# A change to a kernel

A Trainium2 kernel in Tile for eight cores. Each change is traced through the code before it is run; then its result is given, and at the end why.

## The inputs

From the reference program:

~~~python
kernel_name = 'mk_conv_seq_d2_conv_nchw256_r2_9fb0ec'
_drawn_inputs = setup_float32
def setup_float32(seed: int=0):
    np.random.seed(seed)
    _w = jnp.asarray
    def _rec_inputs():
        import jax
        import jax.numpy as jnp
        _gk = jax.random.key(0)
        x = 7.22e-05 + 1 * jax.random.normal(jax.random.fold_in(_gk, 1), (8, 128, 32, 32), jnp.float32)
        return x
    x = _rec_inputs()
    def _L0_conv_setup():
        import jax, jax.numpy as jnp
        import numpy as np
        C = 128
        C_BAR = C // 8
        key = jax.random.key(0)
        ks = jax.random.split(key, 8)
        B, H, W = (8, 32, 32)
        s = lambda fan_in: 1.0 / np.sqrt(fan_in)
        x = jax.random.normal(ks[0], (B, C, H, W), dtype=jnp.float32)
        Wf = jax.random.normal(ks[1], (C_BAR, C), dtype=jnp.float32) * s(C)
        bf = jax.random.normal(ks[2], (C_BAR,), dtype=jnp.float32) * 0.01
        Wg = jax.random.normal(ks[3], (C_BAR, C), dtype=jnp.float32) * s(C)
        bg = jax.random.normal(ks[4], (C_BAR,), dtype=jnp.float32) * 0.01
        Wh = jax.random.normal(ks[5], (C, C), dtype=jnp.float32) * s(C)
        bh = jax.random.normal(ks[6], (C,), dtype=jnp.float32) * 0.01
        gamma = jnp.full((1,), 0.5, dtype=jnp.float32)
        return {'x': x, 'Wf': Wf, 'bf': bf, 'Wg': Wg, 'bg': bg, 'Wh': Wh, 'bh': bh, 'gamma': gamma}
    _L0_conv_all = _L0_conv_setup()
    _L0_conv_in = {k: v for k, v in _L0_conv_all.items() if k in ('Wf', 'bf', 'Wg', 'bg', 'Wh', 'bh', 'gamma')}
    del _L0_conv_all
    def _L1_conv_setup():
        import jax, jax.numpy as jnp
        import numpy as np
        NUM_GROUPS = 32
        NUM_FEATURES = 128
        EPS = 1e-05
        key = jax.random.key(0)
        x = jax.random.normal(key, (32, NUM_FEATURES, 32, 32), dtype=jnp.float32)
        gamma = jnp.ones((NUM_FEATURES,), jnp.float32)
        beta = jnp.zeros((NUM_FEATURES,), jnp.float32)
        return {'x': x, 'gamma': gamma, 'beta': beta}
    _L1_conv_all = _L1_conv_setup()
    _L1_conv_in = {k: v for k, v in _L1_conv_all.items() if k in ('gamma', 'beta')}
    del _L1_conv_all
    return {'x': x, 'L0_conv_Wf': _L0_conv_in['Wf'], 'L0_conv_bf': _L0_conv_in['bf'], 'L0_conv_Wg': _L0_conv_in['Wg'], 'L0_conv_bg': _L0_conv_in['bg'], 'L0_conv_Wh': _L0_conv_in['Wh'], 'L0_conv_bh': _L0_conv_in['bh'], 'L0_conv_gamma': _L0_conv_in['gamma'], 'L1_conv_gamma': _L1_conv_in['gamma'], 'L1_conv_beta': _L1_conv_in['beta']}
def setup_float32(seed=0):
    import zlib
    import numpy as np
    out = dict(_drawn_inputs(seed))
    spreads = {'L1_conv_gamma': (1.0, 0.2), 'L1_conv_beta': (0.0, 0.1)}
    factors = {'L0_conv_bf': 5.102, 'L0_conv_bg': 8.0, 'L0_conv_bh': 3.777}
    for name, (base, spread) in spreads.items():
        noise = np.random.default_rng([zlib.crc32(name.encode()), seed]).standard_normal(out[name].shape)
        drawn = base * np.exp(spread * noise) if base else spread * noise
        out[name] = jnp.asarray(drawn.astype(out[name].dtype))
    for name, factor in factors.items():
        out[name] = (out[name] * factor).astype(out[name].dtype)
    return out
def setup_inputs():
    return {k: jnp.asarray(v).astype(jnp.bfloat16) for k, v in setup_float32(0).items()}
~~~

## The kernel

This version passes the check below.

~~~python
from concourse import mybir
from concourse.masks import make_identity
from concourse.libnrt import ArmIdentity
from concourse.kernels.custom_comms.operand import get_peer_info
F32 = mybir.dt.float32
BF16 = mybir.dt.bfloat16
F16 = mybir.dt.float16
I32 = mybir.dt.int32
U32 = mybir.dt.uint32
U16 = mybir.dt.uint16
ALU = mybir.AluOpType
AF = mybir.ActivationFunctionType
AX = mybir.AxisListType
NB, C, N = 8, 128, 1024
CB = 16
NCH = 8
GROUPS = [list(range(8))]
CHIP_NODE = 128
Z_LO, Z_HI = 1e-25, 1e25
def input_shard_spec():
    return {"x": (("core_a", "core_b", "hbm"), None, None, None)}
def _routes():
    pa = {}
    for k in range(CHIP_NODE):
        arm = ArmIdentity(k, n=CHIP_NODE)
        pa[arm.logical] = arm.pa
    routes = {}
    for src, p in pa.items():
        routes[src] = get_peer_info(p, pa[src - src % 8])
    counts = {
        sum(bin(routes[base + r].peer_dma_mask).count("1") for r in range(1, 8))
        for base in range(0, CHIP_NODE, 8)
    }
    assert len(counts) == 1
    return routes, counts.pop()
def kernel(tc, ins, outs):
    nc = tc.nc
    out = outs[0]
    x = ins["x"][0].rearrange("c h w -> c (h w)")
    outv = out.rearrange("b c h w -> c b (h w)")
    routes, arrivals = _routes()
    with (
        tc.manual_schedule(),
        tc.sbuf_pool(name="const", bufs=1) as cp,
        tc.sbuf_pool(name="work", bufs=1) as wp,
        tc.sbuf_pool(name="p", bufs=4) as pp,
        tc.sbuf_pool(name="small", bufs=3) as sp,
        tc.psum_pool(name="ps_1", bufs=1) as ps1,
    ):
        x_sb = wp.tile([C, N], BF16, name="x_sb")
        wf = cp.tile([CB, C], BF16, name="wf")
        wg = cp.tile([CB, C], BF16, name="wg")
        wh = cp.tile([C, C], BF16, name="wh")
        bf = cp.tile([CB, 1], BF16, name="bf")
        bhB = cp.tile([C, C], BF16, name="bhB")
        gam = cp.tile([C, 1], BF16, name="gam")
        g1 = cp.tile([C, 1], BF16, name="g1")
        b1 = cp.tile([C, 1], BF16, name="b1")
        g1f = cp.tile([C, 1], F32, name="g1f")
        b1f = cp.tile([C, 1], F32, name="b1f")
        warm = cp.tile([C, 512], BF16, name="warm")
        ident = cp.tile([C, C], BF16, name="ident")
        onesf = cp.tile([C, C], F32, name="onesf")
        A = cp.tile([C, C], BF16, name="A")
        bv = cp.tile([C, 1], F32, name="bv")
        whT = cp.tile([C, C], BF16, name="whT")
        gamf = cp.tile([C, 1], F32, name="gamf")
        gbh = cp.tile([C, C], F32, name="gbh")
        ident16 = cp.tile([C, C], F16, name="ident16")
        iota3 = cp.tile([C, 3, C], U16, name="iota3")
        v = wp.tile([C, N], BF16, name="v")
        hT = wp.tile([C, NCH, C], F32, name="hT")
        yT = wp.tile([C, NCH, C + 1], BF16, name="yT")
        y_bf = wp.tile([C, N], BF16, name="y_bf")
        y_all = wp.tile([C, NB, N], BF16, name="y_all")
        cs_all = wp.tile([C, NB, 66], F32, name="cs_all")
        cs = wp.tile([C, 66], F32, name="cs")
        zs = wp.tile([C, NCH], F32, name="zs")
        z2 = wp.tile([C, 2], F32, name="z2")
        nc.vector.memset(warm[:], 0.0)
        nc.gpsimd.dma_start(out=bf[:], in_=ins["L0_conv_bf"][:].unsqueeze(1))
        nc.sync.dma_start(out=wf[:], in_=ins["L0_conv_Wf"][:, :])
        nc.scalar.dma_start(out=wg[:], in_=ins["L0_conv_Wg"][:, :])
        nc.sync.dma_start(out=x_sb[:, 0:512], in_=x[:, 0:512])
        nc.scalar.dma_start(out=x_sb[:, 512:1024], in_=x[:, 512:1024])
        nc.sync.dma_start(out=wh[:], in_=ins["L0_conv_Wh"][:, :])
        nc.sync.dma_start(out=bhB[:], in_=ins["L0_conv_bh"][:].unsqueeze(0).to_broadcast([C, C]))
        nc.scalar.dma_start(out=gam[:], in_=ins["L0_conv_gamma"][:].unsqueeze(0).to_broadcast([C, 1]))
        nc.scalar.preload_act_table_set("natural_log_exp_and_others")
        make_identity(nc, ident[:])
        onesb = cp.tile([C, C], BF16, name="onesb")
        nc.vector.memset(onesb[:], 1.0)
        nc.vector.memset(yT[:, :, C : C + 1], 1.0)
        pid = nc.partition_id()
        def keep_warm(o, n, cols=128):
            for _ in range(n):
                nc.tensor.matmul(o[:, 0:cols], lhsT=warm[:, 0:C], rhs=warm[:, 0:cols], start=True, stop=True)
        with tc.psum_pool(name="ps_st", bufs=1) as st:
            pA = st.tile([C, 512], F32, name="pA")
            pB = st.tile([C, 512], F32, name="pB")
            pV0 = st.tile([C, 512], F32, name="pV0")
            pV1 = st.tile([C, 512], F32, name="pV1")
            keep_warm(pV1, 2, 512)
            keep_warm(pV1, 1)
            nc.tensor.matmul(pA[:, 0:C], lhsT=wf[:], rhs=wg[:], start=True, stop=True)
            nc.tensor.matmul(pB[:, 0:1], lhsT=wg[:], rhs=bf[:], start=True, stop=True)
            nc.vector.tensor_copy(out=A[:], in_=pA[:, 0:C])
            nc.vector.tensor_copy(out=bv[:], in_=pB[:, 0:1])
            keep_warm(pV1, 3)
            nc.tensor.matmul(pV0[:, 0:128], lhsT=A[:], rhs=x_sb[:, 0:128], start=True, stop=True)
            nc.vector.tensor_scalar(out=v[:, 0:128], in0=pV0[:, 0:128], scalar1=bv[:, 0:1], scalar2=None, op0=ALU.add)
            nc.tensor.matmul(pV1[:, 0:384], lhsT=A[:], rhs=x_sb[:, 128:512], start=True, stop=True)
            nc.scalar.activation(v[:, 128:512], pV1[:, 0:384], AF.Identity, bias=bv[:, 0:1])
            pW = st.tile([C, 1024], BF16, name="pA")
            nc.tensor.transpose(pW[:, 0:C], wh[:], ident[:])
            nc.vector.tensor_copy(out=whT[:], in_=pW[:, 0:C])
            s0 = [ps1.tile([C, 512], F32, name=f"hp{h}") for h in range(2)]
            for h in range(2):
                nc.tensor.matmul(s0[h][:], lhsT=v[:, 0:128], rhs=x_sb[:, h * 512 : h * 512 + 512], start=True, stop=True)
            nc.vector.tensor_copy(out=gamf[:], in_=gam[:])
            nc.vector.tensor_scalar(out=gbh[:], in0=bhB[:], scalar1=gamf[:, 0:1], scalar2=None, op0=ALU.mult)
            nc.vector.tensor_copy(out=ident16[:], in_=ident[:])
            nc.vector.memset(onesf[:], 1.0)
        with tc.psum_pool(name="ps_s", bufs=2, reuse_waits="tile") as pss:
            def scores(i):
                s = pss.tile([C, 1024], F32, name="s")
                for h in range(2):
                    sl = slice(h * 512, h * 512 + 512)
                    nc.tensor.matmul(s[:, sl], lhsT=v[:, i * 128 : i * 128 + 128], rhs=x_sb[:, sl], start=True, stop=True)
                return s
            def values(q):
                hp = ps1.tile([C, 4, C], F32, name=f"hp{q}")
                for k in range(4):
                    i = q * 4 + k
                    nc.tensor.matmul(hp[:, k, :], lhsT=x_sb[:, i * 128 : i * 128 + 128], rhs=whT[:], start=(k == 0), stop=(k == 3), skip_group_check=True)
                return hp
            def keep_values(q, hp, lo=0, hi=4):
                n = hi - lo
                nc.vector.scalar_tensor_tensor(out=hT[:, q * 4 + lo : q * 4 + hi, :], in0=hp[:, lo:hi, :], scalar=gamf[:, 0:1], in1=gbh[:].unsqueeze(1).to_broadcast([C, n, C]), op0=ALU.mult, op1=ALU.add)
            def residual(b):
                y = ps1.tile([C, 4, C], F32, name=("yTa", "yTb")[b])
                for k in range(4):
                    j = b * 4 + k
                    nc.tensor.matmul(y[:, k, :], lhsT=x_sb[:, j * 128 : j * 128 + 128], rhs=ident[:], start=(k == 0), stop=False, skip_group_check=True)
                return y
            def probs(i, s, safe):
                P = pp.tile([C, N], BF16, name="P")
                if safe:
                    nm = sp.tile([C, 1], F32, name="nm")
                    nc.vector.tensor_reduce(out=nm[:], in_=s[:], axis=AX.X, op=ALU.max, negate=True)
                    nc.scalar.activation(P[:], s[:], AF.Exp, bias=nm[:, 0:1], accum_out=zs[:, i : i + 1])
                elif isinstance(s, list):
                    for h in range(2):
                        nc.scalar.activation(P[:, h * 512 : h * 512 + 512], s[h][:], AF.Exp, accum_out=z2[:, h : h + 1])
                    nc.vector.tensor_tensor(out=zs[:, i : i + 1], in0=z2[:, 0:1], in1=z2[:, 1:2], op=ALU.add)
                else:
                    nc.scalar.activation(P[:], s[:], AF.Exp, accum_out=zs[:, i : i + 1])
                return P
            def scaled(i):
                rr = sp.tile([C, 1], F32, name="rr")
                nc.vector.reciprocal(rr[:], zs[:, i : i + 1])
                hn = sp.tile([C, C], BF16, name="hn")
                nc.vector.tensor_scalar(out=hn[:], in0=hT[:, i, :], scalar1=rr[:, 0:1], scalar2=None, op0=ALU.mult)
                return hn
            def mix(i, P, hn, ys):
                for j in range(NCH):
                    nc.tensor.matmul(ys[j // 4][:, j % 4, :], lhsT=P[:, j * 128 : j * 128 + 128], rhs=hn[:], start=False, stop=(i == NCH - 1), skip_group_check=True)
            def finish(ys, check=False):
                ysq = wp.tile([C, NCH, C], BF16, name="ysq")
                if check:
                    lo = wp.tile([C, NCH], F32, name="lo")
                    cnt = wp.tile([C, 1], F32, name="cnt")
                    nc.vector.tensor_scalar(out=lo[:], in0=zs[:], scalar1=Z_LO, scalar2=None, op0=ALU.is_ge)
                    nc.vector.scalar_tensor_tensor(out=lo[:], in0=zs[:], scalar=Z_HI, in1=lo[:], op0=ALU.is_le, op1=ALU.mult, accum_out=cnt[:])
                for k in (0, 2):
                    nc.vector.tensor_copy(out=yT[:, k : k + 2, 0:C], in_=ys[0][:, k : k + 2, :])
                    nc.scalar.copy(yT[:, 4 + k : 6 + k, 0:C], ys[1][:, k : k + 2, :])
                for eng, k in ((nc.gpsimd, 0), (nc.vector, 2), (nc.vector, 4)):
                    eng.tensor_tensor(out=ysq[:, k : k + 2, :], in0=yT[:, k : k + 2, 0:C], in1=yT[:, k : k + 2, 0:C], op=ALU.mult)
                nc.scalar.activation(ysq[:, 6:8, :], yT[:, 6:8, 0:C], AF.Square)
                G = pss.tile([C, 1024], F32, name="s")
                sqb = ps1.tile([C, 512], F32, name="hp0")
                for j in (0, 1, 4, 5, 2, 3, 6, 7):
                    nc.tensor.matmul(G[:, 0 : C + 1], lhsT=yT[:, j, 0:C], rhs=yT[:, j, :], start=(j == 0), stop=(j == 7))
                order = (2, 3, 0, 1, 6, 7, 4, 5)
                for j in order:
                    nc.tensor.matmul(sqb[:, 0:C], lhsT=onesb[:], rhs=ysq[:, j, :], start=(j == order[0]), stop=(j == order[-1]), skip_group_check=True)
                    nc.tensor.matmul(sqb[:, C : C + 1], lhsT=ysq[:, j, :], rhs=onesb[:, 0:1], start=False, stop=(j == order[-1]), skip_group_check=True)
                if check:
                    fl = ps1.tile([C, 512], F32, name="hp1")
                    nc.tensor.matmul(fl[0:1, 0:1], lhsT=onesf[:, 0:1], rhs=cnt[:], start=True, stop=True)
                tp = [ps1.tile([C, 1024], BF16, name=n) for n in ("yTa", "yTb")]
                for j in range(NCH):
                    nc.tensor.transpose(tp[j // 4][:, (j % 4) * 128 : (j % 4) * 128 + 128], yT[:, j, 0:C], ident[:])
                r = wp.tile([C, C + 1], F32, name="r")
                st_ = wp.tile([C, 2], F32, name="st_")
                nc.vector.tensor_scalar(out=st_[:, 0:1], in0=G[:, C : C + 1], scalar1=1.0 / 4096.0, scalar2=None, op0=ALU.mult)
                nc.scalar.activation(r[:], sqb[:, 0 : C + 1], AF.Ln)
                nc.vector.tensor_scalar(out=st_[:, 1:2], in0=sqb[:, C : C + 1], scalar1=1.0 / 4096.0, scalar2=1e-5 / 4.0, op0=ALU.mult, op1=ALU.add)
                if check:
                    nc.scalar.copy(flag[:], fl[0:1, 0:1])
                    keep_warm(ps1.tile([C, 512], F32, name="hp1"), 6)
                nc.scalar.activation(r[:], r[:], AF.Exp, scale=-0.5)
                nc.scalar.activation(y_bf[:, 0:512], tp[0][:, 0:512], AF.Copy, scale=g1f[:, 0:1])
                hilo = cs[:, 64:66].bitcast(BF16).rearrange("p (t h) -> p t h", h=2)
                nc.vector.tensor_copy(out=hilo[:, :, 0], in_=st_[:])
                nc.vector.tensor_tensor(out=hilo[:, :, 1], in0=st_[:], in1=hilo[:, :, 0], op=ALU.subtract)
                nc.vector.tensor_scalar(out=r[:], in0=r[:], scalar1=1e12, scalar2=None, op0=ALU.min)
                nc.vector.scalar_tensor_tensor(out=cs[:, 0:64].bitcast(F16), in0=G[:, 0:C], scalar=r[:, C : C + 1], in1=r[:, 0:C], op0=ALU.mult, op1=ALU.mult)
                nc.vector.tensor_scalar(out=y_bf[:, 512:1024], in0=tp[1][:, 0:512], scalar1=g1f[:, 0:1], scalar2=None, op0=ALU.mult)
            Ps = [probs(0, s0, False)]
            s_tiles = {1: scores(1), 2: scores(2)}
            pV2 = ps1.tile([C, 512], F32, name="yTb")
            nc.tensor.matmul(pV2[:], lhsT=A[:], rhs=x_sb[:, 512:1024], start=True, stop=True)
            def keep_v2(lo, hi):
                nc.vector.tensor_scalar(out=v[:, 512 + lo : 512 + hi], in0=pV2[:, lo:hi], scalar1=bv[:, 0:1], scalar2=None, op0=ALU.add)
            hp0 = values(0)
            hp1 = values(1)
            ya = residual(0)
            keep_v2(0, 256)
            keep_values(0, hp0, 0, 2)
            Ps.append(probs(1, s_tiles.pop(1), False))
            hn = scaled(0)
            keep_v2(256, 512)
            hn1 = scaled(1)
            s_tiles[3] = scores(3)
            ys = [ya, residual(1)]
            mix(0, Ps[0], hn, ys)
            hn = hn1
            keep_values(0, hp0, 2, 4)
            keep_values(1, hp1)
            with tc.collective(replica_groups=GROUPS, shared_outs=[cs_all[:], y_all[:]], sems=2) as cc:
                nc.gpsimd.iota(iota3[:], pattern=[[0, 3], [1, C]], base=0, channel_multiplier=0)
                nc.gpsimd.dma_start(out=g1[:], in_=ins["L1_conv_gamma"][:].unsqueeze(1))
                nc.gpsimd.dma_start(out=b1[:], in_=ins["L1_conv_beta"][:].unsqueeze(1))
                nc.gpsimd.tensor_copy(out=g1f[:], in_=g1[:])
                nc.gpsimd.tensor_copy(out=b1f[:], in_=b1[:])
                for i in range(1, NCH):
                    if i + 1 < NCH:
                        Ps.append(probs(i + 1, s_tiles.pop(i + 1), False))
                    if i + 3 < NCH:
                        s_tiles[i + 3] = scores(i + 3)
                    if i > 1:
                        hn = scaled(i)
                    mix(i, Ps[i], hn, ys)
                flag = wp.tile([1, 1], I32, name="flag")
                finish(ys, check=True)
                good = nc.values_load(flag[0:1, 0:1], min_val=0, max_val=C * NCH)
                with tc.If(good < C * NCH):
                    ys = [residual(0), residual(1)]
                    for i in range(NCH):
                        s = scores(i)
                        P = probs(i, s, True)
                        hn = scaled(i)
                        mix(i, P, hn, ys)
                    finish(ys)
                for arm in tc.SwitchCoreId([mybir.EngineType.Pool], n=CHIP_NODE):
                    r = arm.logical % 8
                    to = routes[arm.logical]
                    how = dict(pid=to.peer_pid, routing_id=to.peer_routing_id, dma_engine_mask=to.peer_dma_mask)
                    if r == 0:
                        cc.wait_entry_barrier(synchronizes=[])
                    else:
                        cc.remote_dma(cs_all[:, r, :], cs[:], remote_sem=cc.sems[0], **how)
                        for h in (0, 512):
                            cc.remote_dma(y_all[:, r, h : h + 512], y_bf[:, h : h + 512], remote_sem=cc.sems[1], **how)
                with tc.If(pid == 0):
                    CC = pss.tile([C, 1024], F32, name="s")
                    nc.vector.tensor_copy(out=cs_all[:, 0, 64:66], in_=cs[:, 64:66])
                    nc.tensor.matmul(CC[:, 0:C], lhsT=ident16[:], rhs=cs[:, 0:64].bitcast(F16), start=True, stop=False)
                    wps = ps1.tile([C, 512], F32, name="hp0")
                    keep_warm(wps, 10)
                    cc.wait_inc(cc.sems[0], arrivals, acquire=[cs_all[:, 1:NB, :]])
                    cc.wait_inc(cc.sems[1], 2 * arrivals, acquire=[y_all[:, 1:NB, :]])
                    for b in range(1, NB):
                        nc.tensor.matmul(CC[:, 0:C], lhsT=ident16[:], rhs=cs_all[:, b, 0:64].bitcast(F16), start=False, stop=(b == NB - 1))
                    na = wp.tile([C, C], F32, name="na")
                    nc.vector.tensor_scalar(out=na[:].bitcast(I32), in0=CC[:, 0:C].bitcast(I32), scalar1=-2147483648, scalar2=None, op0=ALU.bitwise_or)
                    m8 = wp.tile([C, 8], F32, name="m8")
                    nc.vector.max(out=m8[:], in_=na[:])
                    ix = wp.tile([C, 8], U16, name="ix")
                    nc.vector.max_index(out=ix[:], in_max=m8[:], in_values=na[:])
                    oh = wp.tile([C, 3, C], BF16, name="oh")
                    nc.vector.tensor_tensor(out=oh[:], in0=iota3[:], in1=ix[:, 1:4].unsqueeze(2).to_broadcast([C, 3, C]), op=ALU.is_equal)
                    MT = pss.tile([C, 1024], F32, name="s")
                    nc.tensor.matmul(MT[:, 0:C], lhsT=ident[:], rhs=ident[:], start=True, stop=False)
                    for k in range(3):
                        nc.tensor.matmul(MT[:, 0:C], lhsT=oh[:, k, :], rhs=ident[:], start=False, stop=(k == 2))
                    MTs = wp.tile([C, C], BF16, name="MTs")
                    nc.vector.tensor_copy(out=MTs[:], in_=MT[:, 0:C])
                    gs = pss.tile([C, 1024], F32, name="s")
                    hl = cs_all[:, :, 64:66].bitcast(BF16).rearrange("p b (t h) -> p t b h", h=2)
                    for h in range(2):
                        nc.tensor.matmul(gs[:, 0:16], lhsT=MTs[:], rhs=hl[:, :, :, h], start=(h == 0), stop=(h == 1))
                    var = wp.tile([C, NB], F32, name="var")
                    nm1 = wp.tile([C, NB], F32, name="nm1")
                    rstd = wp.tile([C, NB], F32, name="rstd")
                    d0 = wp.tile([C, 1], F32, name="d0")
                    d = wp.tile([C, NB], F32, name="d")
                    nc.scalar.activation(var[:], gs[:, 0:8], AF.Square)
                    nc.vector.tensor_tensor(out=var[:], in0=gs[:, 8:16], in1=var[:], op=ALU.subtract)
                    nc.vector.tensor_scalar(out=nm1[:], in0=gs[:, 0:8], scalar1=g1f[:, 0:1], scalar2=-1.0, op0=ALU.mult, op1=ALU.mult)
                    nc.scalar.activation(var[:], var[:], AF.Ln)
                    nc.scalar.activation(rstd[:], var[:], AF.Exp, scale=-0.5)
                    nc.vector.tensor_scalar(out=d0[:], in0=nm1[:, 0:1], scalar1=rstd[:, 0:1], scalar2=b1f[:, 0:1], op0=ALU.mult, op1=ALU.add)
                    nc.gpsimd.tensor_tensor(out=d[:], in0=nm1[:], in1=rstd[:], op=ALU.mult)
                    nc.gpsimd.tensor_scalar(out=d[:], in0=d[:], scalar1=b1f[:, 0:1], scalar2=None, op0=ALU.add)
                    o_sb = wp.tile([C, NB, N], BF16, name="o_sb")
                    pieces = [(0, 0, 512), (0, 512, 1024)] + [(b, 0, N) for b in range(1, NB)]
                    for k, (b, lo_, hi_) in enumerate(pieces):
                        src = y_bf if b == 0 else y_all[:, b, :]
                        dd = d0[:, 0:1] if b == 0 else d[:, b : b + 1]
                        nc.vector.tensor_scalar(out=o_sb[:, b, lo_:hi_], in0=src[:, lo_:hi_], scalar1=rstd[:, b : b + 1], scalar2=dd, op0=ALU.mult, op1=ALU.add)
                        eng = nc.sync if k % 2 == 0 else nc.scalar
                        eng.dma_start(out=outv[:, b, lo_:hi_], in_=o_sb[:, b, lo_:hi_])
~~~

## The check

Each version is built for the chip and then run in the instruction-level simulator with its race detector on. The run must end, and the outputs must be finite and agree with the reference within bounds. A version can fail by a data race, a semaphore race, a deadlock, NaN or inf, wrong values, a read of memory that it has not written, or a refusal by the build. The simulator fills memory that was never written with NaN and refuses most reads of bytes that still belong to an earlier tile. Tile gives a tile its slot at its first write; tiles of one tag take their slots in the order in which the code first writes them, while other ready work may be reordered; a deadlock over slots is found when the kernel is built. The race detector takes semaphore waits and drains, with what follows from them, as order. Queue order serves between TensorE's matmuls and transposes, except in the row-tile case below; on another engine it does not order a compute instruction's write after an earlier compute instruction's read, whatever the distance. It also counts as data races, when nothing orders them, two engines on one PSUM bank and 32-partition quadrant, reads included; two matmuls from different row tiles of one tiling mode into one bank and quadrant; and two Pool instructions in which different Q7 cores both read or both write the same 16 partitions, the cores being counted from each operand's start partition. A wait on an engine's compute instruction covers its earlier compute instructions. Most reads of SBUF or PSUM bytes last written under another tensor's name are refused, padding included.

## Change 1, to the kernel above

~~~diff
--- before.py
+++ after.py
@@ -165,48 +165,56 @@
             def mix(i, P, hn, ys):
                 for j in range(NCH):
                     nc.tensor.matmul(ys[j // 4][:, j % 4, :], lhsT=P[:, j * 128 : j * 128 + 128], rhs=hn[:], start=False, stop=(i == NCH - 1), skip_group_check=True)
-            def finish(ys, check=False):
+            r = wp.tile([C, C + 1], F32, name="r")
+            def moments(ys, check=False):
+                good = None
                 ysq = wp.tile([C, NCH, C], BF16, name="ysq")
                 if check:
                     lo = wp.tile([C, NCH], F32, name="lo")
                     cnt = wp.tile([C, 1], F32, name="cnt")
+                    flag = wp.tile([1, 1], I32, name="flag")
+                    fl = ps1.tile([C, 512], F32, name="hp1")
                     nc.vector.tensor_scalar(out=lo[:], in0=zs[:], scalar1=Z_LO, scalar2=None, op0=ALU.is_ge)
                     nc.vector.scalar_tensor_tensor(out=lo[:], in0=zs[:], scalar=Z_HI, in1=lo[:], op0=ALU.is_le, op1=ALU.mult, accum_out=cnt[:])
+                    nc.tensor.matmul(fl[0:1, 0:1], lhsT=onesf[:, 0:1], rhs=cnt[:], start=True, stop=True)
+                def square(eng, lo_, hi_):
+                    eng.tensor_tensor(out=ysq[:, lo_:hi_, :], in0=yT[:, lo_:hi_, 0:C], in1=yT[:, lo_:hi_, 0:C], op=ALU.mult)
                 for k in (0, 2):
                     nc.vector.tensor_copy(out=yT[:, k : k + 2, 0:C], in_=ys[0][:, k : k + 2, :])
                     nc.scalar.copy(yT[:, 4 + k : 6 + k, 0:C], ys[1][:, k : k + 2, :])
-                for eng, k in ((nc.gpsimd, 0), (nc.vector, 2), (nc.vector, 4)):
-                    eng.tensor_tensor(out=ysq[:, k : k + 2, :], in0=yT[:, k : k + 2, 0:C], in1=yT[:, k : k + 2, 0:C], op=ALU.mult)
+                square(nc.gpsimd, 0, 1)
+                square(nc.vector, 4, 6)
+                square(nc.vector, 2, 4)
+                square(nc.vector, 1, 2)
+                if check:
+                    nc.scalar.copy(flag[:], fl[0:1, 0:1])
                 nc.scalar.activation(ysq[:, 6:8, :], yT[:, 6:8, 0:C], AF.Square)
                 G = pss.tile([C, 1024], F32, name="s")
                 sqb = ps1.tile([C, 512], F32, name="hp0")
                 for j in (0, 1, 4, 5, 2, 3, 6, 7):
                     nc.tensor.matmul(G[:, 0 : C + 1], lhsT=yT[:, j, 0:C], rhs=yT[:, j, :], start=(j == 0), stop=(j == 7))
-                order = (2, 3, 0, 1, 6, 7, 4, 5)
+                order = (0, 4, 5, 2, 3, 1, 6, 7)
                 for j in order:
                     nc.tensor.matmul(sqb[:, 0:C], lhsT=onesb[:], rhs=ysq[:, j, :], start=(j == order[0]), stop=(j == order[-1]), skip_group_check=True)
                     nc.tensor.matmul(sqb[:, C : C + 1], lhsT=ysq[:, j, :], rhs=onesb[:, 0:1], start=False, stop=(j == order[-1]), skip_group_check=True)
                 if check:
-                    fl = ps1.tile([C, 512], F32, name="hp1")
-                    nc.tensor.matmul(fl[0:1, 0:1], lhsT=onesf[:, 0:1], rhs=cnt[:], start=True, stop=True)
+                    good = nc.values_load(flag[0:1, 0:1], min_val=0, max_val=C * NCH)
+                hilo = cs[:, 64:66].bitcast(BF16)
+                for t, src in ((0, G), (1, sqb)):
+                    if t:
+                        nc.scalar.activation(r[:], sqb[:, 0 : C + 1], AF.Ln)
+                    nc.vector.tensor_scalar(out=hilo[:, 2 * t : 2 * t + 1], in0=src[:, C : C + 1], scalar1=1.0 / 4096.0, scalar2=None, op0=ALU.mult)
+                    nc.vector.scalar_tensor_tensor(out=hilo[:, 2 * t + 1 : 2 * t + 2], in0=src[:, C : C + 1], scalar=1.0 / 4096.0, in1=hilo[:, 2 * t : 2 * t + 1], op0=ALU.mult, op1=ALU.subtract)
+                return G, good
+            def pack(G):
                 tp = [ps1.tile([C, 1024], BF16, name=n) for n in ("yTa", "yTb")]
                 for j in range(NCH):
                     nc.tensor.transpose(tp[j // 4][:, (j % 4) * 128 : (j % 4) * 128 + 128], yT[:, j, 0:C], ident[:])
-                r = wp.tile([C, C + 1], F32, name="r")
-                st_ = wp.tile([C, 2], F32, name="st_")
-                nc.vector.tensor_scalar(out=st_[:, 0:1], in0=G[:, C : C + 1], scalar1=1.0 / 4096.0, scalar2=None, op0=ALU.mult)
-                nc.scalar.activation(r[:], sqb[:, 0 : C + 1], AF.Ln)
-                nc.vector.tensor_scalar(out=st_[:, 1:2], in0=sqb[:, C : C + 1], scalar1=1.0 / 4096.0, scalar2=1e-5 / 4.0, op0=ALU.mult, op1=ALU.add)
-                if check:
-                    nc.scalar.copy(flag[:], fl[0:1, 0:1])
-                    keep_warm(ps1.tile([C, 512], F32, name="hp1"), 6)
+                keep_warm(ps1.tile([C, 512], F32, name="hp1"), 6)
                 nc.scalar.activation(r[:], r[:], AF.Exp, scale=-0.5)
-                nc.scalar.activation(y_bf[:, 0:512], tp[0][:, 0:512], AF.Copy, scale=g1f[:, 0:1])
-                hilo = cs[:, 64:66].bitcast(BF16).rearrange("p (t h) -> p t h", h=2)
-                nc.vector.tensor_copy(out=hilo[:, :, 0], in_=st_[:])
-                nc.vector.tensor_tensor(out=hilo[:, :, 1], in0=st_[:], in1=hilo[:, :, 0], op=ALU.subtract)
                 nc.vector.tensor_scalar(out=r[:], in0=r[:], scalar1=1e12, scalar2=None, op0=ALU.min)
                 nc.vector.scalar_tensor_tensor(out=cs[:, 0:64].bitcast(F16), in0=G[:, 0:C], scalar=r[:, C : C + 1], in1=r[:, 0:C], op0=ALU.mult, op1=ALU.mult)
+                nc.scalar.activation(y_bf[:, 0:512], tp[0][:, 0:512], AF.Copy, scale=g1f[:, 0:1])
                 nc.vector.tensor_scalar(out=y_bf[:, 512:1024], in0=tp[1][:, 0:512], scalar1=g1f[:, 0:1], scalar2=None, op0=ALU.mult)
             Ps = [probs(0, s0, False)]
             s_tiles = {1: scores(1), 2: scores(2)}
@@ -243,9 +251,7 @@
                     if i > 1:
                         hn = scaled(i)
                     mix(i, Ps[i], hn, ys)
-                flag = wp.tile([1, 1], I32, name="flag")
-                finish(ys, check=True)
-                good = nc.values_load(flag[0:1, 0:1], min_val=0, max_val=C * NCH)
+                G, good = moments(ys, check=True)
                 with tc.If(good < C * NCH):
                     ys = [residual(0), residual(1)]
                     for i in range(NCH):
@@ -253,7 +259,8 @@
                         P = probs(i, s, True)
                         hn = scaled(i)
                         mix(i, P, hn, ys)
-                    finish(ys)
+                    G, _ = moments(ys)
+                pack(G)
                 for arm in tc.SwitchCoreId([mybir.EngineType.Pool], n=CHIP_NODE):
                     r = arm.logical % 8
                     to = routes[arm.logical]
@@ -269,7 +276,7 @@
                     nc.vector.tensor_copy(out=cs_all[:, 0, 64:66], in_=cs[:, 64:66])
                     nc.tensor.matmul(CC[:, 0:C], lhsT=ident16[:], rhs=cs[:, 0:64].bitcast(F16), start=True, stop=False)
                     wps = ps1.tile([C, 512], F32, name="hp0")
-                    keep_warm(wps, 10)
+                    keep_warm(wps, 14)
                     cc.wait_inc(cc.sems[0], arrivals, acquire=[cs_all[:, 1:NB, :]])
                     cc.wait_inc(cc.sems[1], 2 * arrivals, acquire=[y_all[:, 1:NB, :]])
                     for b in range(1, NB):
@@ -288,28 +295,31 @@
                         nc.tensor.matmul(MT[:, 0:C], lhsT=oh[:, k, :], rhs=ident[:], start=False, stop=(k == 2))
                     MTs = wp.tile([C, C], BF16, name="MTs")
                     nc.vector.tensor_copy(out=MTs[:], in_=MT[:, 0:C])
+                    hl = cs_all[:, :, 64:66].bitcast(BF16).rearrange("p b (t h) -> p t b h", h=2)
+                    ga = ps1.tile([C, 512], F32, name="hp1")
                     gs = pss.tile([C, 1024], F32, name="s")
-                    hl = cs_all[:, :, 64:66].bitcast(BF16).rearrange("p b (t h) -> p t b h", h=2)
-                    for h in range(2):
-                        nc.tensor.matmul(gs[:, 0:16], lhsT=MTs[:], rhs=hl[:, :, :, h], start=(h == 0), stop=(h == 1))
+                    for t in (ga, gs):
+                        for h in range(2):
+                            nc.tensor.matmul(t[:, 0:16], lhsT=MTs[:], rhs=hl[:, :, :, h], start=(h == 0), stop=(h == 1))
+                    msq = wp.tile([C, NB], F32, name="msq")
                     var = wp.tile([C, NB], F32, name="var")
                     nm1 = wp.tile([C, NB], F32, name="nm1")
                     rstd = wp.tile([C, NB], F32, name="rstd")
-                    d0 = wp.tile([C, 1], F32, name="d0")
+                    yc = wp.tile([C, N], BF16, name="yc")
                     d = wp.tile([C, NB], F32, name="d")
-                    nc.scalar.activation(var[:], gs[:, 0:8], AF.Square)
-                    nc.vector.tensor_tensor(out=var[:], in0=gs[:, 8:16], in1=var[:], op=ALU.subtract)
+                    nc.scalar.activation(msq[:], ga[:, 0:8], AF.Square, scale=1.0)
                     nc.vector.tensor_scalar(out=nm1[:], in0=gs[:, 0:8], scalar1=g1f[:, 0:1], scalar2=-1.0, op0=ALU.mult, op1=ALU.mult)
+                    nc.vector.scalar_tensor_tensor(out=var[:], in0=gs[:, 8:16], scalar=1e-5, in1=msq[:], op0=ALU.add, op1=ALU.subtract)
                     nc.scalar.activation(var[:], var[:], AF.Ln)
                     nc.scalar.activation(rstd[:], var[:], AF.Exp, scale=-0.5)
-                    nc.vector.tensor_scalar(out=d0[:], in0=nm1[:, 0:1], scalar1=rstd[:, 0:1], scalar2=b1f[:, 0:1], op0=ALU.mult, op1=ALU.add)
+                    nc.vector.tensor_scalar(out=yc[:], in0=y_bf[:], scalar1=nm1[:, 0:1], scalar2=None, op0=ALU.add)
                     nc.gpsimd.tensor_tensor(out=d[:], in0=nm1[:], in1=rstd[:], op=ALU.mult)
                     nc.gpsimd.tensor_scalar(out=d[:], in0=d[:], scalar1=b1f[:, 0:1], scalar2=None, op0=ALU.add)
                     o_sb = wp.tile([C, NB, N], BF16, name="o_sb")
                     pieces = [(0, 0, 512), (0, 512, 1024)] + [(b, 0, N) for b in range(1, NB)]
                     for k, (b, lo_, hi_) in enumerate(pieces):
-                        src = y_bf if b == 0 else y_all[:, b, :]
-                        dd = d0[:, 0:1] if b == 0 else d[:, b : b + 1]
+                        src = yc if b == 0 else y_all[:, b, :]
+                        dd = b1f[:, 0:1] if b == 0 else d[:, b : b + 1]
                         nc.vector.tensor_scalar(out=o_sb[:, b, lo_:hi_], in0=src[:, lo_:hi_], scalar1=rstd[:, b : b + 1], scalar2=dd, op0=ALU.mult, op1=ALU.add)
                         eng = nc.sync if k % 2 == 0 else nc.scalar
                         eng.dma_start(out=outv[:, b, lo_:hi_], in_=o_sb[:, b, lo_:hi_])
~~~

### Trace

**Step 1. The diff, hunk by hunk.**
- `finish` splits into `moments` (squares, G, sqb, hi/lo pair, `Ln`) and `pack` (transposes, `Exp`, products, y_bf). `r` moves to kernel scope.
- `flag` and `fl` (tag `hp1`) move into `moments`, earlier. `values_load` moves in before the hi/lo ops.
- Squares are resliced: gpsimd 0:1, vector 4:6, 2:4, 1:2, scalar 6:8. `order` changes.
- `st_` goes. The hi/lo pair is written straight from PSUM, and eps leaves the pair.
- Call site: `G, good = moments(ys, check=True)`; inside the `If`, `G, _ = moments(ys)`; after it, `pack(G)`.
- Core 0: warm count 14, second tile `ga` (tag `hp1`), `msq`, eps added at `var`, `yc` replaces `d0`.

**Step 2. Squares.** `square` covers 0:1, 4:6, 2:4 and 1:2, and the activation covers 6:8, so all eight slices are written. The order (0, 4, 5, 2, 3, 1, 6, 7) names each j once. It starts at `order[0]` = 0 with `start=True` on the 128-column matmul, and column 128 follows with `start=False` in the same bank, whose bits the first one has cleared. The sums are unchanged. All inputs of the Pool op are in SBUF.

**Step 3. Does `fl` take `hp1` too early?** The earlier tile under `hp1` is the list entry `s0[1]`, then `values(1)`, read last by `keep_values(1, hp1)` before the collective. `fl` is first written by the matmul on `cnt`, after that read in code order, and Tile adds the wait over the slot. `cnt` is written by the `accum_out` of the line before the matmul. `flag` is written by `nc.scalar.copy(flag[:], fl[0:1, 0:1])` ahead of `values_load`. The next `hp1` user, the warm tile in `pack`, waits for that copy. Closed.

**Step 4. Is `r` shadowed?** `r = arm.logical % 8` rebinds the kernel-scope name that the closures read. `pack(G)`, the last reader, is called before the `SwitchCoreId` loop, so it still sees the tile. In the not-taken path `r[:]` is written by the first `moments`, and in the taken path it is written again under the same tile. Nothing fails here.

**Step 5. Hi/lo pair.** `hilo` is now [C, 4] bf16 with index 2t+h, the same layout as the old `(t h)`. `hi` = src/4096 rounded to bf16, and `lo` = src/4096 − hi. One PSUM input and one SBUF input is legal for VectorE. eps: formerly 1e-5/4 on each of four channels, together 1e-5; now `scalar=1e-5` is added once to `gs[:, 8:16]`, followed by the subtraction of `msq`. Equal. ScalarE's `Ln` and VectorE both read sqb's bank; Tile orders two engines on one bank.

**Step 6. Core 0's tail.** `ga` and `gs` are in different banks, so the `Square` on `ga` does not meet VectorE's reads of `gs`. `yc` = y·g1 − mean·g1, then `yc*rstd + b1f`: algebraically the old result. `yc` is written whole, [C, 1024], before pieces 0 and 1 read it. `yc` adds 2 KiB per partition, which is small. The DMA pieces are unchanged.

**Step 7. Which tile is `G` in `pack(G)`?** Python runs the body of `with tc.If(good < C * NCH):` unconditionally while building, so `G, _ = moments(ys)` rebinds `G` every time. `pack(G)` after the block therefore always names the second G tile, called G' here. G' is written only by the matmuls `nc.tensor.matmul(G[:, 0 : C + 1], ...)` emitted inside the `If`. The reader is outside: `nc.vector.scalar_tensor_tensor(out=cs[:, 0:64].bitcast(F16), in0=G[:, 0:C], ...)`. In the old code that reader sat inside `finish`, beside its own G, in both paths.

**Step 8. Can both tiles be the same bytes?** The `s` tag has two slots of 4 KiB, two banks each. Taking the slots in turn: scores 1..7 take 0,1,0,1,0,1,0. G is the eighth, slot 1. Inside the `If`, scores 0..7 take 0,1,0,1,0,1,0,1, and G' takes slot 0. Nine tiles after G is an odd distance, so the slots differ. On the not-taken path slot 0 holds what scores(7) wrote, [C, 1024] of scores. If the allocator chose slot 1 instead, the bytes would be G's but last written under another tile's name, which the check refuses as well.

**Step 9. Is the `If` taken on these inputs?** `cnt` counts, per partition, the row sums `zs` in [1e-25, 1e25]; 128 × 8 = 1024 in all, and the branch needs less than 1024. x is near unit normal. Wf and Wg are scaled by 1/√128, so f and g have 16 entries of about unit size, and `bf` adds about 0.05. A score has spread near 4 and row maxima of roughly 10 to 25. Then Z lies between about 1e3 and about 1e12, far inside the bounds. Every one of the 1024 rows passes, `good` = 1024, and the body is skipped on all eight cores.

**Step 10. Outcome on the skipped path.** The matmuls into G' never execute. `pack` runs the transposes into `yTa`/`yTb`, reads `yT` and `r`, which are valid, then reads `G'[:, 0:C]`. Those bytes belong to the scores(7) tile, so the simulator refuses the read. Were it let through, `cs[:, 0:64]` would hold raw scores scaled by `r`, the top-four channel choice from `nc.vector.max` would be arbitrary, and the values would be wrong. That comes only if the refusal does not.

**Step 11. Remaining places.** `tp` reuses `yTa`/`yTb` after the last readers of `ys` in either path; the residual tiles in the `If` share the tags and the waits are Tile's. `sqb` (tag `hp0`) is read only inside each `moments`, so the same rebinding does not bite there. `hilo` and `r` are buffers common to both paths. The scheduler's treatment of a tile first written in a conditional block and read after it is in no printed line; either way the executed writes are absent.

**Step 12. Weighing.** One fault is found, certain on every schedule: a PSUM read through a tile written only in a skipped branch, while its slot still belongs to an earlier `s` tile. It is met in `pack`, before any remote transfer. Wrong values would be the second guess, if the slot's ownership went unnoticed. Squares, hi/lo, `hp1` reuse and core 0's arithmetic close. The forecast is a refused read of another tile's data.

Verdict before the run: it reads memory that it has not written, or goes out of bounds (chance of passing: 5 in 100).

### Result

The version read memory that it had not written, or went out of bounds.

~~~text
concourse.bass_interp.WorkerFailure: Worker process crashed during simulation: 1 (exit code 1), 2 (exit code 1), 3 (exit code 1), 4 (exit code 1), 5 (exit code 1), 6 (exit code 1), 7 (exit code 1), 8 (exit code 1)
Worker 1 raised RuntimeError: Attempt to read data for psum tensor s_608 (id: 33) accessed memory that's potentially conflicting with
- s_317 (line 126, id: 19)
(The other workers' errors are in this exception's `raised`, and on stderr.)
~~~

## Trying a fix

Steps 7, 8 and 10 found it: `s_608` (id 33) is the second G tile, and `s_317` (line 126, id 19) likely an earlier `scores` tile. `pack` needs a buffer filled on both paths; PSUM is full, so one SBUF copy serves.

~~~diff
--- before.py
+++ after.py
@@ -167,4 +167,5 @@
                     nc.tensor.matmul(ys[j // 4][:, j % 4, :], lhsT=P[:, j * 128 : j * 128 + 128], rhs=hn[:], start=False, stop=(i == NCH - 1), skip_group_check=True)
             r = wp.tile([C, C + 1], F32, name="r")
+            Gm = wp.tile([C, C], F32, name="Gm")
             def moments(ys, check=False):
                 good = None
@@ -200,4 +201,5 @@
                 if check:
                     good = nc.values_load(flag[0:1, 0:1], min_val=0, max_val=C * NCH)
+                nc.vector.tensor_copy(out=Gm[:], in_=G[:, 0:C])
                 hilo = cs[:, 64:66].bitcast(BF16)
                 for t, src in ((0, G), (1, sqb)):
@@ -206,5 +208,5 @@
                     nc.vector.tensor_scalar(out=hilo[:, 2 * t : 2 * t + 1], in0=src[:, C : C + 1], scalar1=1.0 / 4096.0, scalar2=None, op0=ALU.mult)
                     nc.vector.scalar_tensor_tensor(out=hilo[:, 2 * t + 1 : 2 * t + 2], in0=src[:, C : C + 1], scalar=1.0 / 4096.0, in1=hilo[:, 2 * t : 2 * t + 1], op0=ALU.mult, op1=ALU.subtract)
-                return G, good
+                return Gm, good
             def pack(G):
                 tp = [ps1.tile([C, 1024], BF16, name=n) for n in ("yTa", "yTb")]
~~~

`Gm` is allocated once and written by `moments` before the `If`, and rewritten by it only when the branch runs, as `r` and `yT` are. Each PSUM G is then read only beside its matmuls. The copy stays fp32, so values hold, and it adds 512 bytes per partition. The remaining risk is a fault in the tail of core 0 or in the earlier `hp1` reuse that the refusal hid; both traced clean. Chance of passing: 86 in 100.

The patched version passed the check.

The pass confirms that the refused read is gone and the values agree on the path taken; it likely leaves the copy inside the `If` unexercised, and the patched version was not run on a chip. The patch cures the fault. It gives up the direct read of `G` from PSUM for one more VectorE copy and 512 bytes per partition. The code shows no other place to mend.

## Why change 1 failed

The check's ownership rule decides: most reads, this one included, must find bytes last written under their own tile's name. Before the change, `finish` held each G together with its reader, so both were executed or both were skipped. A chip would be harmed too (not run): by the code, `cs` would be made from old scores, and the channel choice from it would be arbitrary.

The trace in hindsight. The forecast was right, by the real cause. Step 7 decided it, with the rebinding of `G` by the branch body; steps 8 to 10 followed it to the refused read. Recounted, seven score tiles, the first G, eight more score tiles and the second G give slots 0, 1 and 0 for `scores(7)`, the first G and the second G, as step 8 has it.

Step 9's score spread, row maxima and Z range were an estimate; the message, blaming what is likely an older score tile, fits a skipped block. Step 11 left open how a tile first written in a conditional block is treated: the kernel was built, and the simulator refused the read. The pass of the patched version bears out the closing of squares, hi/lo pair, `hp1` reuse and core 0's arithmetic in step 12, on the path that was run.

To carry over. When a helper is split so that its reader moves after a `tc.If`, check that the tile handle the reader holds is written on the path where the block is skipped; a name rebound inside the block always ends as the branch's tile.
